# A change to a kernel

A Trainium2 kernel in raw Bass. Each change is traced through the code before it is run; then its result is given, and at the end why.

## The inputs

From the reference program:

~~~python
kernel_name = 'mk_prb_d1_jaxref_r8_d59b60'
_drawn_inputs = setup_inputs
def setup_inputs(seed: int=0):
    np.random.seed(seed)
    _w = jnp.asarray
    def _L0_attn_setup():
        import jax, jax.numpy as jnp
        import numpy as np
        N_HEADS = 16
        ROPE_BASE = 10000.0
        def _rope_tables(seq_len, d_head, dtype):
            inv_freq = 1.0 / ROPE_BASE ** (jnp.arange(0, d_head, 2, dtype=jnp.float32) / d_head)
            t = jnp.arange(seq_len, dtype=jnp.float32)
            freqs = t[:, None] * inv_freq[None, :]
            return (jnp.cos(freqs).astype(dtype), jnp.sin(freqs).astype(dtype))
        def _apply_rope(x, cos, sin):
            half = x.shape[-1] // 2
            x1, x2 = (x[..., :half], x[..., half:])
            return jnp.concatenate([x1 * cos - x2 * sin, x2 * cos + x1 * sin], axis=-1)
        key = jax.random.key(seed)
        k1, k2, k3 = jax.random.split(key, 3)
        d_model = 128
        x = jax.random.normal(k1, (2, 256, d_model), dtype=jnp.float32)
        w_qkv = jax.random.normal(k2, (d_model, 3 * d_model), dtype=jnp.float32) * d_model ** (-0.5)
        w_out = jax.random.normal(k3, (d_model, d_model), dtype=jnp.float32) * d_model ** (-0.5)
        return {'x': x, 'w_qkv': w_qkv, 'w_out': w_out}
    _L0_attn_in = _L0_attn_setup()
    def _L0_ffn_setup():
        import jax, jax.numpy as jnp
        import numpy as np
        D_MODEL = 128
        D_FF = 512
        NUM_EXPERTS = 8
        B, N = (16, 128)
        key = jax.random.key(seed)
        ks = jax.random.split(key, 7)
        s_in = 1.0 / np.sqrt(D_MODEL)
        s_ff = 1.0 / np.sqrt(D_FF)
        return {'x': jax.random.normal(ks[0], (B, N, D_MODEL), dtype=jnp.float32), 'Wr': jax.random.uniform(ks[1], (D_MODEL, NUM_EXPERTS), jnp.float32, -s_in, s_in), 'br': jax.random.uniform(ks[2], (NUM_EXPERTS,), jnp.float32, -s_in, s_in), 'W1': jax.random.uniform(ks[3], (NUM_EXPERTS, D_MODEL, D_FF), jnp.float32, -s_in, s_in), 'b1': jax.random.uniform(ks[4], (NUM_EXPERTS, D_FF), jnp.float32, -s_in, s_in), 'W2': jax.random.uniform(ks[5], (NUM_EXPERTS, D_FF, D_MODEL), jnp.float32, -s_ff, s_ff), 'b2': jax.random.uniform(ks[6], (NUM_EXPERTS, D_MODEL), jnp.float32, -s_ff, s_ff)}
    _L0_ffn_in = _L0_ffn_setup()
    _d = {'L0_attn_x': _L0_attn_in['x'], 'L0_attn_w_qkv': _L0_attn_in['w_qkv'], 'L0_attn_w_out': _L0_attn_in['w_out'], 'L0_ffn_Wr': _L0_ffn_in['Wr'], 'L0_ffn_br': _L0_ffn_in['br'], 'L0_ffn_W1': _L0_ffn_in['W1'], 'L0_ffn_b1': _L0_ffn_in['b1'], 'L0_ffn_W2': _L0_ffn_in['W2'], 'L0_ffn_b2': _L0_ffn_in['b2']}
    _x0 = _d['L0_attn_x']
    _d['L0_attn_x'] = jax.random.normal(jax.random.fold_in(jax.random.key(seed), 1), (16, 512, 128), dtype=_x0.dtype)
    del _x0
    return _d
def setup_inputs(seed=0):
    import zlib
    import numpy as np
    out = dict(_drawn_inputs(seed))
    spreads = {}
    factors = {'L0_ffn_b1': 3.023}
    for name, (base, spread) in spreads.items():
        noise = np.random.default_rng([zlib.crc32(name.encode()), seed]).standard_normal(out[name].shape)
        drawn = base * np.exp(spread * noise) if base else spread * noise
        out[name] = jnp.asarray(drawn.astype(out[name].dtype))
    for name, factor in factors.items():
        out[name] = (out[name] * factor).astype(out[name].dtype)
    return out
~~~

## The kernel

This version passes the check below. Parts that the changes do not touch are left out, as marked.

~~~python
import concourse.bass as bass
from concourse import mybir
from contextlib import ExitStack
def layernorm_attention_moe_kernel(
    nc: bass.Bass,
    x: bass.AP,
    w_qkv: bass.AP,
    w_out: bass.AP,
    Wr: bass.AP,
    br: bass.AP,
    W1: bass.AP,
    b1: bass.AP,
# ... lines 13 to 24 left out
):
# ... lines 26 to 32 left out
    B, S, D = x.shape
    E, _, F = W1.shape
    H = 16
    DH = D // H
    SCALE = float(DH) ** -0.5
    EPS = 1e-5
    TT = S // 128
    FC = F // 128
    KB = 64
    NBLK = S // KB
    PH = 4
    SLOTS = 18
    BANK = 512
    HALF_COLS = 4 * S
    RUNS = [(0, 0, 3), (1, 24, 2), (2, 40, 1)]
    M_ROW = 6 * DH
    ROWS = M_ROW + 3
    ROW_GROUP = 64
    def pieces(chunk):
# ... lines 52 to 54 left out
        return [(chunk % 2, j, 0)] + ([(chunk % 2, 8 - j, S - KB * j)] if j else [])
    PLACE = {(pp, j): (c, col) for c in range(9) for pp, j, col in pieces(c)}
    GAPS = 12
    def cluster(c):
        k = 3 * (c // 2)
# ... lines 60 to 66 stand in the diff
    def masked_after(half, group):
        return half * N_MASK // 2 + 2 * sum(GROUP_OPS[:group + 1])
# ... lines 69 to 78 left out
    def at(n_per_row, b, off, j):
        if isinstance(b, tuple):
            return b[0] * (2 * n_per_row) + ((b[1] + off) * n_per_row + j + 1)
        return min((b + off) * n_per_row + j + 1, B * n_per_row)
    def later(value):
        return not isinstance(value, int) or value > 0
# ... lines 85 to 92 left out
    with ctx:
        def sb(name, shape, dt):
            return ctx.enter_context(nc.sbuf_tensor(name, shape, dt))
        def sem(name):
            return ctx.enter_context(nc.semaphore(name))
        q_stack = [sb(f"q_stack{i}", [128, 2 * HALF_COLS], bf16) for i in range(2)]
# ... lines 99 to 101 left out
        x_in = sb("x_in", [128, TT, D], fp32)
        x_res = sb("x_res", [128, TT, D], fp32)
        out_sb = sb("out_sb", [128, TT, D], fp32)
        xnT = [sb(f"xnT{i}", [128, S], fp32) for i in range(2)]
        x_sum = sb("x_sum", [128, 1], fp32)
        stats = sb("stats", [128, TT, 6], fp32)
        mean_var = sb("mean_var", [128, TT, 2], fp32)
        var_eps = sb("var_eps", [128, TT], fp32)
        rstd = sb("rstd", [128, TT], fp32)
        minus_half = sb("minus_half", [128, TT], fp32)
        rope_a = sb("rope_a", [128, 2, S], fp32)
        rope_b = sb("rope_b", [128, 2, S], fp32)
# ... lines 114 to 120 stand in the diff
        denom = sb("denom", [128, S], fp32)
        recip = sb("recip", [128, 4 * 16], fp32)
        hT = sb("hT", [128, FC, S], fp32)
        ffn = [sb(f"ffn{i}", [128, TT, D], fp32) for i in range(2)]
        resid = sb("resid", [128, TT, D], fp32)
        w1_sb = sb("w1_sb", [128, F], fp32)
        w1_hi = sb("w1_hi", [128, F], fp32r)
# ... lines 128 to 134 left out
        xnT_hi = [sb(f"xnT_hi{i}", [128, S], fp32r) for i in range(2)]
# ... lines 136 to 142 left out
        ident = sb("ident", [128, 128], fp32)
# ... lines 144 to 146 left out
        ring_ps = [ctx.enter_context(nc.psum_tensor(f"ring_ps{i}", [128, 2 * BANK], fp32)) for i in range(3)]
        pv_ps = ctx.enter_context(nc.psum_tensor("pv_ps", [128, BANK], fp32))
        misc_ps = ctx.enter_context(nc.psum_tensor("misc_ps", [128, BANK], fp32))
# ... lines 150 to 153 left out
        w_ready = sem("w_ready")
# ... lines 155 to 158 left out
        stats_done = sem("stats_done")
        aggr_done = sem("aggr_done")
# ... lines 161 to 164 left out
        xnT_done = sem("xnT_done")
        hi_done = sem("hi_done")
        lo_done = sem("lo_done")
        w1_hi_done = sem("w1_hi_done")
# ... lines 169 to 173 left out
        expert_loaded = sem("expert_loaded")
        proj_done = sem("proj_done")
        rope_done = sem("rope_done")
# ... lines 177 to 181 left out
        parts_written = [[sem(f"{qk}_written{h}") for h in range(2)] for qk in "qk"]
        stack_loaded = [sem(f"stack_loaded{h}") for h in range(2)]
        max_mm_done = sem("max_mm_done")
        block_max_done = sem("block_max_done")
# ... lines 186 to 191 stand in the diff
        masked = sem("masked")
        v_ps_done = sem("v_ps_done")
        v_done = sem("v_done")
        pv_done = sem("pv_done")
        pv_copied = sem("pv_copied")
        pv_written = sem("pv_written")
        gathered = sem("gathered")
        recip_done = sem("recip_done")
        recip_written = sem("recip_written")
        recip_spread = sem("recip_spread")
        attn_done = sem("attn_done")
        proj_out_done = sem("proj_out_done")
        residual_done = sem("residual_done")
        out_done = sem("out_done")
        ffn1_done = sem("ffn1_done")
        relu_done = sem("relu_done")
# ... lines 208 to 219 stand in the diff
                step(b, b % 2, lambda off, b=b: 0 <= b + off < B)
        @block.sync
        def _(sp):
            sp.dma_start(x_in[:, :, :], x_v[0, :, :, :]).then_inc(x_loaded, 16)
            sp.dma_start(ident[:, :], ident_dram).then_inc(ident_loaded, 16)
# ... lines 225 to 235 left out
            for i in range(2):
                for g in range(2):
                    sp.dma_start(k_stack[i][ROW_GROUP * g + M_ROW:ROW_GROUP * g + ROWS, :],
                                 ones_dram[:, 0:2 * HALF_COLS]).then_inc(stack_const, 16)
            def write_parts(b, qk):
                split = value(sp, at(2, b, 2, qk))
                for half in range(2):
                    if qk == 0 and later(v := at(LOADS, b, 1, LOADS - 1)):
                        sp.wait_ge(stack_loaded[half], v)
                    if half == 0:
# ... lines 246 to 257 stand in the diff
                        to = slice(ROW_GROUP * g + row, ROW_GROUP * g + row + n * DH)
                        if qk == 0:
                            sp.dma_start(q_stack[par][to, cols],
                                         src[:, q_part:q_part + 1, :].to_broadcast([DH, n, HALF_COLS]))\
# ... lines 262 to 280 stand in the diff
                sp.wait_ge(const_loaded, CONSTS)
                if later(first):
                    sp.wait_ge(ffn_done, first)
# ... lines 284 to 288 left out
                sp.dma_start(w2_sb[1 - par][:, :, :], W2[e, :, :].rearrange("(c p) d -> p c d", p=128))\
                  .then_inc(expert_loaded, 16)
                with nc.allow_non_contiguous_dma(reason="a bias value per partition"):
                    sp.dma_start(b1_sb[1 - par][:, :], b1[e, :].rearrange("(c p) -> p c", p=128))\
                      .then_inc(expert_loaded, 16)
                    sp.dma_start(b2_sb[1 - par][:, :], b2[e, :].unsqueeze(0).to_broadcast([128, D]))\
                      .then_inc(expert_loaded, 16)
            def step(b, par, has):
# ... lines 297 to 321 stand in the diff
                if has(3):
                    load_experts(b, par)
            rows(sp, step)
            sp.wait_ge(stored, 16 * B)
        @block.gpsimd
        def _(pool):
            pool.memset(minus_half[:, :], -0.5).then_inc(half_ready, 1)
            pool.wait_ge(half_ready, 1)
            def fill_pads():
                pads = [(0, 8, 8, 1.0), (0, 16, 16, 0.0), (64, 0, 16, 0.0), (64, 24, 8, 1.0)]
                pool.wait_ge(rstd_done, 1)
                for n in range(8):
                    first, col, width, fill = pads[n % 4]
# ... lines 335 to 338 left out
            def diagonals(group, r):
                heads = slice(64 * r, 64 * r + 64)
# ... lines 341 to 362 left out
            def residual(b, par):
                pool.wait_ge(ffn_done, at(1, b, -1, 0))
                pool.wait_ge(res_loaded, at(16, b, -1, 15))
                if later(v := at(1, b, -2, 0)):
                    pool.wait_ge(out_done, v)
                pool.tensor_tensor(resid[:, :, :], ffn[1 - par][:, :, :], x_res[:, :, :], ALU.add)\
                    .then_inc(residual_done, 1)
# ... lines 370 to 375 stand in the diff
            def rest_of_xnT(b, par):
                pool.wait_ge(hi_done, at(1, b, 3, 0))
                pool.tensor_tensor(xnT_lo[1 - par][:, :], xnT[1 - par][:, :], xnT_hi[1 - par][:, :],
                                   ALU.subtract).then_inc(lo_done, 1)
            def normalise(b):
                pool.wait_ge(recip_spread, at(16, b, -1, 15))
                pool.tensor_tensor(numer[:, :], numer[:, :], denom[:, :], ALU.mult).then_inc(attn_done, 1)
            def rotate(b, qk):
                pool.wait_ge(rope_done, at(4, b, 2, 2 * qk + 1))
                pool.tensor_tensor(rope_a[:, qk, :], rope_a[:, qk, :], rope_b[:, qk, :], ALU.add)\
                    .then_inc(rotated, 1)
            def rest(b, qk):
                pool.wait_ge(part0_done, at(2, b, 2, qk))
                pool.tensor_tensor(rope_b[:, qk, :], rope_a[:, qk, :], parts[:, qk, 0, :], ALU.subtract)\
                    .then_inc(rest_done, 1)
            def last_part(b, qk):
                pool.wait_ge(part1_done, at(2, b, 2, qk))
                pool.tensor_tensor(parts[:, qk, 2, :], rope_b[:, qk, :], parts[:, qk, 1, :], ALU.subtract)\
# ... lines 394 to 423 stand in the diff
        @block.scalar
        def _(act):
# ... lines 426 to 428 left out
            def exp(b, k):
                act.wait_ge(scores_done, at(SLOTS, b, 0, k))
                last = k % 9 // 2
# ... lines 432 to 435 left out
            def copy_pv(b, off, half):
                act.wait_ge(pv_done, at(N_PV, b, off, 5 * half + 4))
                if half == 0 and later(v := at(32, b, off - 1, 31)):
                    act.wait_ge(pv_written, v)
                nc.scalar.activation(pv_sb[:, half, :], pv_ps[:, :], ACT.Copy).then_inc(pv_copied, 1)
            def write_pv(b, off, half):
                act.wait_ge(pv_copied, at(2, b, off, half))
# ... lines 443 to 459 stand in the diff
                  .then_inc(relu_done, 1)
            def copy_v(b, par):
# ... lines 462 to 464 left out
                for r in range(2):
                    nc.scalar.activation(
                        v_pad[1 - par][64 * r:64 * r + 64, :, :, 16 * r:16 * r + 8],
                        misc_ps[64 * r:64 * r + 64, :].rearrange("k (j p d) -> k j p d", j=NBLK, d=DH),
                        ACT.Copy).then_inc(v_done, 1)
            def copy_xnT(b, par):
                if later(v := at(1, b, 2, 0)):
                    act.wait_ge(route_ps_done, v)
# ... lines 473 to 478 stand in the diff
                if i == 0 and later(v := at(16, b, 1, 15)):
                    for half in range(2):
                        act.wait_ge(parts_written[qk][half], v)
                nc.scalar.activation(parts[:, qk, i, :], src[:, qk, :], ACT.Copy)\
# ... lines 483 to 500 stand in the diff
                        if has(2):
                            part(b, 0, 0)
                        if has(1):
                            relu(b, 1, 1 - par, 3)
# ... lines 505 to 530 stand in the diff
        @block.tensor
        def _(pe):
            pe.wait_ge(ident_loaded, 16)
            def slot_cols(half, r, pp):
                return half * HALF_COLS + (2 * r + pp) * S
            def scores(b, par, k, has):
# ... lines 537 to 546 left out
                for pp, j, col in pieces(chunk):
                    for g in range(2):
                        heads = slice(ROW_GROUP * g, ROW_GROUP * g + ROWS)
# ... lines 550 to 556 left out
            def max_scores(b, par, k, has):
# ... lines 558 to 578 left out
                for i, (pp, j, col) in enumerate(here):
                    width = S - KB * j
                    for g in range(2):
                        heads = slice(ROW_GROUP * g, ROW_GROUP * g + M_ROW)
                        for r in range(2):
                            c = slot_cols(half, r, pp)
                            last = nc.tensor.matmul(
                                max_buf(k)[64 * r:64 * r + 64, BANK * g + col:BANK * g + col + width],
                                q_stack[1 - par][heads, c + width - KB:c + width],
                                k_stack[1 - par][heads, c:c + width],
                                start=False, stop=i == n - 1, skip_group_check=True)
                last.then_inc(max_mm_done, 1)
            def pv(b, off, par, half, i):
                if i == 0:
                    pe.wait_ge(v_done, at(2, b, off, 1))
# ... lines 594 to 602 stand in the diff
                pe.wait_ge(masked, at(N_MASK, b, off, masked_after(half, i) - 1))
                for j in PV_PARTS[i]:
                    for p in range(PH):
                        ch, col = PLACE[p % 2, j]
                        col += BANK * (p // 2)
                        last = nc.tensor.matmul(pv_ps[32 * p:32 * p + 32, KB * j:S],
                                                v_pad[par][:, j, PH * half + p, :],
# ... lines 610 to 615 stand in the diff
                    pe.wait_ge(pv_copied, v)
                for r in range(2):
                    last = nc.tensor.matmul(pv_ps[32 * r:32 * r + 32, 0:KB],
                                            row_max[:, half, :, :].rearrange("q p i -> q (p i)"),
                                            ident[:, KB * r:KB * r + KB], start=True, stop=True)
                last.then_inc(maxT_done, 1)
# ... lines 622 to 625 left out
            def project(b, off, par, i):
                if i == 0 or b == -3:
                    pe.wait_ge(lo_done, at(1, b, off, 0))
                split_product(proj_bank(b, i), w_rope_hi[:, i, :], w_rope_lo[:, i, :], par).then_inc(proj_done, 1)
# ... lines 630 to 634 left out
            def ffn2(b, par):
                pe.wait_ge(relu_done, at(FC, b, 1, FC - 1))
                for t in range(TT):
                    for c in range(FC):
                        last = nc.tensor.matmul(misc_ps[:, 128 * t:128 * t + 128],
                                                hT[:, c, 128 * t:128 * t + 128], w2_sb[1 - par][:, c, :],
                                                start=(c == 0), stop=(c == FC - 1))
                last.then_inc(ffn2_done, 1)
# ... lines 643 to 670 left out
            def misc(b, par, c, has):
# ... lines 672 to 691 left out
                if c == 4 and has(2) and b != -2:
                    pe.wait_ge(relu_done, at(FC, b, 1, 3))
                    project(b, 2, par, 3)
                if c == 5 and has(1):
                    if has(2):
                        pe.wait_ge(rope_done, at(4, b, 2, 3))
# ... lines 698 to 745 stand in the diff
                    for what, k in cluster(c):
                        if what == "s" and has(0):
# ... lines 748 to 750 left out
                    if c in PV_GAP and has(PV_GAP[c][0]):
# ... lines 752 to 757 stand in the diff
            def order_weights():
                w_rope = hT[:, :, 0:D]
                dve.wait_ge(const_loaded, CONSTS)
                for qk in range(2):
# ... lines 762 to 779 left out
            def row_maxima(b, off, half):
                dve.wait_ge(block_max_done, at(SLOTS, b, off, 9 * half + 8))
                for j in range(NBLK):
                    chunk, col = PLACE[0, j]
                    n, a = NBLK - j, col // KB
                    if chunk == 8:
                        src = block_max[:, half, 8, :].rearrange("q (g p a) -> q g p a", g=2, p=2)
                    else:
                        src = block_max[:, half, chunk:chunk + 2, :].rearrange("q p (g a) -> q g p a", g=2)[:, :, :, a:a + n]
                    dst = row_max[:, half, :, NBLK - 1 - j].rearrange("q (g p) -> q g p", g=2)
                    nc.vector.tensor_reduce(dst, src, AX.X, ALU.max).then_inc(row_max_done, 1)
            def split_max(b, off, half):
                mT = pv_ps[0:64, 0:KB]
                if later(v := at(M_LOADS, b, off - 1, M_LOADS - 1)):
# ... lines 794 to 807 stand in the diff
                if later(v := at(2, b, off - 1, i // 2)):
                    dve.wait_ge(part2_done, v)
                nc.vector.tensor_tensor(dst[:, i // 2, :], proj_bank(b, i), table[:, :], ALU.mult)\
                  .then_inc(rope_done, 1)
# ... lines 812 to 827 left out
            def top_expert(b):
# ... lines 829 to 831 left out
                if later(v := at(64, b, 2, 63)):
                    dve.wait_ge(expert_loaded, v)
                nc.vector.max_index(route_idx[:, :], route_max[:, :], route[:, :]).then_inc(expert_done, 1)
# ... lines 835 to 849 stand in the diff
                for t in range(TT):
                    nc.vector.tensor_scalar(x_in[:, t, :], x_in[:, t, :], mean_var[:, t, 0:1], rstd[:, t:t + 1],
                                            ALU.subtract, ALU.mult).then_inc(xn_done, 1)
            def add_bias(b, par):
                dve.wait_ge(ffn2_done, at(1, b, 1, 0))
                if later(v := at(1, b, -1, 0)):
                    dve.wait_ge(residual_done, v)
                nc.vector.tensor_tensor(ffn[1 - par][:, :, :],
                                        misc_ps[:, :].rearrange("p (t d) -> p t d", d=D),
                                        b2_sb[1 - par][:, :].unsqueeze(1).to_broadcast([128, TT, D]),
                                        ALU.add).then_inc(ffn_done, 1)
            def add_residual(b):
                dve.wait_ge(proj_out_done, at(1, b, -1, 0))
                dve.wait_ge(residual_done, at(1, b, -1, 0))
                if later(v := at(16, b, -2, 15)):
                    dve.wait_ge(stored, v)
                nc.vector.tensor_tensor(out_sb[:, :, :], misc_ps[:, :].rearrange("p (t d) -> p t d", d=D),
# ... lines 867 to 919 stand in the diff
_OUTS = [((16, 512, 128), 'float32')]
def _constants():
# ... lines 922 to 924 left out
    S, DH, KB, MASKED = 512, 8, 64, -1e30
    ident = np.eye(128, dtype=np.float32)
# ... lines 927 to 955 left out
    args.append(nc.dram_tensor("pv_dram", (256, 512), _mybir.dt.float32, kind="Internal").ap())
# ... lines 957 to 960 left out
~~~

## The check

Each version is built for the chip and then run in the instruction-level simulator with its race detector on. The run must end, and the outputs must be finite and agree with the reference within bounds. A version can fail by a data race, a semaphore race, a deadlock, NaN or inf, wrong values, a read of memory that it has not written, or a refusal by the build. The simulator fills memory that was never written with NaN and refuses most reads of bytes that still belong to an earlier tile. The race detector takes semaphore waits and drains, with what follows from them, as order. Queue order serves between TensorE's matmuls and transposes, except in the row-tile case below; on another engine it does not order a compute instruction's write after an earlier compute instruction's read, whatever the distance. It also counts as data races, when nothing orders them, two engines on one PSUM bank and 32-partition quadrant, reads included; two matmuls from different row tiles of one tiling mode into one bank and quadrant; and two Pool instructions in which different Q7 cores both read or both write the same 16 partitions, the cores being counted from each operand's start partition. A wait on an engine's compute instruction covers its earlier compute instructions. Most reads of SBUF or PSUM bytes last written under another tensor's name are refused, padding included.

## Change 1, to the kernel above

~~~diff
--- before.py
+++ after.py
@@ -60,7 +60,7 @@
         return [("s", k), ("m", k), ("s", k + 1)] if c % 2 == 0 else [("m", k + 1), ("s", k + 2), ("m", k + 2)]
     def chunks(kind, c):
         return [k for what, k in cluster(c) if what == kind]
-    GROUP_GAP = {1: (0, 0), 2: (0, 1), 3: (0, 2), 4: (0, 3), 5: (0, 4),
+    GROUP_GAP = {1: (0, 0), 2: (0, 1), 3: (0, 2), 4: (0, 3),
                  6: (1, 0), 8: (1, 1), 9: (1, 2), 10: (1, 3), 11: (1, 4)}
     GROUP_OPS = [1, 2, 2, 2, 1]
     N_MASK = 2 * 2 * sum(GROUP_OPS)
@@ -114,7 +114,7 @@
         parts = sb("parts", [128, 2, 3, S], bf16)
         block_max = sb("block_max", [128, 2, 9, 16], fp32)
         row_max = sb("row_max", [128, 2, PH, NBLK], fp32)
-        m_rest = sb("m_rest", [64, KB], fp32)
+        m_rest = sb("m_rest", [64, 2, KB], fp32)
         m_parts = sb("m_parts", [64, 2, 3, KB], bf16)
         pv_sb = sb("pv_sb", [128, 2, S], fp32)
         numer = sb("numer", [128, S], fp32)
@@ -186,6 +186,7 @@
         row_max_done = sem("row_max_done")
         maxT_done = sem("maxT_done")
         m_split = sem("m_split")
+        m_last = sem("m_last")
         m_rows_loaded = [sem(f"m_rows_loaded{h}") for h in range(2)]
         scores_done = sem("scores_done")
         exp_done = sem("exp_done")
@@ -208,12 +209,22 @@
         ffn2_done = sem("ffn2_done")
         ffn_done = sem("ffn_done")
         stored = sem("stored")
+        turned = sem("turned")
+        last_recip = sem("last_recip")
+        last_attn = sem("last_attn")
+        turned_back = sem("turned_back")
         def proj_bank(b, i):
             return ring_ps[i // 2][:, BANK * (i % 2):BANK * (i % 2) + BANK] if b == -3 else misc_ps[:, :]
         def scores_buf(k):
             return ring_ps[2 * k % 3]
         def max_buf(k):
             return ring_ps[(2 * k + 1) % 3]
+        def m_rows(half, par, part, r):
+            col = half * HALF_COLS + 2 * S * r
+            return (q_stack[par][M_ROW + part:128:ROW_GROUP, col:col + 2 * S].rearrange("g (a q) -> g a q", q=KB),
+                    m_parts[32 * r:32 * r + 32, half, part, :])
+        tokens_ps = [ring_ps[0][:, BANK * half:BANK * half + BANK] for half in range(2)]
+        attn_ps = ring_ps[1][:, 0:BANK]
         block = ctx.enter_context(nc.Block())
         def rows(eng, step):
             for b in range(-3, B + 1):
@@ -246,12 +257,12 @@
                         sp.wait_ge(part2_done, split)
                     sp.dma_start(parts_view((q_parts_dram, k_parts_dram)[qk], half),
                                  parts[64 * half:64 * half + 64, qk, :, :]).then_inc(parts_written[qk][half], 16)
-            def load_stack(b, off, half, par, last_use, qk):
+            def load_stack(b, off, half, par, last_use, qk, groups=(0, 1)):
                 if later(last_use):
                     sp.wait_ge(scores_done, last_use)
                 sp.wait_ge(parts_written[qk][half], at(16, b, off, 15))
                 cols = slice(half * HALF_COLS, (half + 1) * HALF_COLS)
-                for g in range(2):
+                for g in groups:
                     src = (q_parts_dram, k_parts_dram)[qk][half, 0:3 * DH, g * HALF_COLS:(g + 1) * HALF_COLS]\
                         .rearrange("(c d) n -> d c n", c=3)
                     for q_part, row, n in RUNS:
@@ -262,19 +273,26 @@
                               .then_inc(stack_loaded[half], 16)
                         else:
                             sp.dma_start(k_stack[par][to, cols], src[:, 0:n, :]).then_inc(stack_loaded[half], 16)
-            def load_m_rows(b, off, half, par):
-                sp.wait_ge(m_split, at(8, b, off, 4 * half + 3))
+            def load_m_rows(b, half, par):
+                sp.wait_ge(m_last, at(2, b, 0, half))
                 for part in range(3):
                     for r in range(2):
-                        col = half * HALF_COLS + 2 * S * r
-                        sp.dma_start(q_stack[par][M_ROW + part:128:ROW_GROUP, col:col + 2 * S]
-                                     .rearrange("g (a q) -> g a q", q=KB), m_parts[32 * r:32 * r + 32, half, part, :])\
-                          .then_inc(m_rows_loaded[half], 16)
+                        sp.dma_start(*m_rows(half, par, part, r)).then_inc(m_rows_loaded[half], 16)
             def gather(b, off):
                 sp.wait_ge(pv_written, at(32, b, off, 31))
                 heads = pv_dram.rearrange("(h e d) n -> h e d n", e=2, d=DH)
                 sp.dma_start(recip[:, :], heads[:, 1, 0, :]).then_inc(gathered, 16)
                 sp.dma_start(numer[:, :], heads[:, 0, :, :]).then_inc(gathered, 16)
+            def write_recips(b):
+                heads = pv_dram.rearrange("(h e d) n -> h e d n", e=2, d=DH)
+                sp.wait_ge(recip_done, at(1, b, -1, 0))
+                sp.dma_start(heads[:, 1, 0, :], recip[:, :]).then_inc(recip_written, 16)
+            def spread_recips(b):
+                heads = pv_dram.rearrange("(h e d) n -> h e d n", e=2, d=DH)
+                sp.wait_ge(recip_written, at(16, b, -1, 15))
+                if later(v := at(1, b, -2, 0)):
+                    sp.wait_ge(attn_done, v)
+                sp.dma_start(denom[:, :], heads[:, 1, 0:1, :].to_broadcast([16, DH, S])).then_inc(recip_spread, 16)
             def load_experts(b, par):
                 first, second = value(sp, at(1, b, 1, 0)), value(sp, at(1, b, 3, 0))
                 split = value(sp, at(1, b, 2, 0)) if b != -3 else None
@@ -297,25 +315,28 @@
                 if has(1):
                     for qk in range(2):
                         load_stack(b, 1, 1, 1 - par, at(SLOTS, b, -1, 17), qk)
-                if has(-1):
+                if has(0):
+                    load_m_rows(b, 1, par)
+                if has(-1) and b != B:
                     gather(b, -1)
-                if has(0):
-                    load_m_rows(b, 0, 1, par)
-                if has(2):
-                    write_parts(b, 0)
-                    load_stack(b, 2, 0, par, at(SLOTS, b, 0, 8), 0)
-                    write_parts(b, 1)
                 if has(0):
                     if later(v := at(1, b, -1, 0)):
                         sp.wait_ge(residual_done, v)
                     sp.dma_start(x_res[:, :, :], x_v[row(b, 0), :, :, :]).then_inc(res_loaded, 16)
+                if has(2):
+                    write_parts(b, 0)
+                if has(-1) and b != B:
+                    write_recips(b)
                 if has(4):
                     sp.wait_ge(xnT_ps_done, at(1, b, 3, 0))
                     sp.dma_start(x_in[:, :, :], x_v[row(b, 4), :, :, :]).then_inc(x_loaded, 16)
+                if has(-1) and b != B:
+                    spread_recips(b)
                 if has(2):
+                    load_stack(b, 2, 0, par, at(SLOTS, b, 0, 8), 0, (0,))
+                    write_parts(b, 1)
+                    load_stack(b, 2, 0, par, at(SLOTS, b, 0, 8), 0, (1,))
                     load_stack(b, 2, 0, par, at(SLOTS, b, 0, 8), 1)
-                if has(1):
-                    load_m_rows(b, 1, 0, 1 - par)
                 if has(-1):
                     sp.wait_ge(out_done, at(1, b, -1, 0))
                     sp.dma_start(out_v[row(b, -1), :, :, :], out_sb[:, :, :]).then_inc(stored, 16)
@@ -370,6 +391,10 @@
             def deviations(b):
                 pool.wait_ge(var_done, at(1, b, 3, 0))
                 pool.tensor_tensor(rstd[:, :], var_eps[:, :], minus_half[:, :], ALU.pow).then_inc(rstd_done, 1)
+            def last_of_max(b, off, half):
+                pool.wait_ge(m_split, at(6, b, off, 3 * half + 2))
+                pool.tensor_tensor(m_parts[:, half, 2, :], m_rest[:, half, :], m_parts[:, half, 1, :], ALU.subtract)\
+                    .then_inc(m_last, 1)
             def rest_of_w1(b):
                 pool.wait_ge(w1_hi_done, at(1, b, 2, 0))
                 pool.tensor_tensor(w1_lo[:, :], w1_sb[:, :], w1_hi[:, :], ALU.subtract).then_inc(w1_lo_done, 1)
@@ -394,30 +419,36 @@
                     .then_inc(part2_done, 1)
             def step(b, par, has):
                 for c in range(GAPS):
+                    if c == 0 and has(3):
+                        deviations(b)
                     if c == 0 and has(-1):
                         residual(b, par)
+                    if c == 2 and has(0):
+                        last_of_max(b, 0, 1)
+                    if c == 5 and has(2):
+                        if b != -2:
+                            rotate(b, 1)
+                        last_part(b, 0)
+                    if c == 6 and has(2) and b != -2:
+                        rest(b, 1)
+                    if c == 6 and has(0):
+                        mask_group(b, 0, 4)
+                    if c == 7 and has(2) and b != -2:
+                        last_part(b, 1)
+                    if c in GROUP_GAP and has(0):
+                        mask_group(b, *GROUP_GAP[c])
                     if c == 1 and has(2):
                         rotate(b, 0)
-                    if c == 5 and has(2) and b != -2:
-                        rotate(b, 1)
-                    if c == 5 and has(3):
-                        deviations(b)
-                    if c == 6 and has(2):
-                        if b != -2:
-                            rest(b, 1)
-                        last_part(b, 0)
-                        if b != -2:
-                            last_part(b, 1)
-                    if c in GROUP_GAP and has(0):
-                        mask_group(b, *GROUP_GAP[c])
                     if c == 3 and has(2):
                         rest(b, 0)
-                    if c == 6 and has(2):
+                    if c == 7 and has(3):
+                        rest_of_xnT(b, par)
+                    if c == 7 and has(2):
                         rest_of_w1(b)
-                    if c == 8 and has(-1):
+                    if c == 8 and has(1):
+                        last_of_max(b, 1, 0)
+                    if c == 9 and has(-1) and b != B:
                         normalise(b)
-                    if c == 9 and has(3):
-                        rest_of_xnT(b, par)
                     if c == 7 and b == -3:
                         fill_pads()
             rows(pool, step)
@@ -443,17 +474,6 @@
                 if half == 0 and later(v := at(16, b, off - 1, 15)):
                     act.wait_ge(recip_spread, v)
                 nc.scalar.dma_start(pv_dram[128 * half:128 * half + 128, :], pv_sb[:, half, :]).then_inc(pv_written, 16)
-            def write_recips(b):
-                heads = pv_dram.rearrange("(h e d) n -> h e d n", e=2, d=DH)
-                act.wait_ge(recip_done, at(1, b, -1, 0))
-                nc.scalar.dma_start(heads[:, 1, 0, :], recip[:, :]).then_inc(recip_written, 16)
-            def spread_recips(b):
-                heads = pv_dram.rearrange("(h e d) n -> h e d n", e=2, d=DH)
-                act.wait_ge(recip_written, at(16, b, -1, 15))
-                if later(v := at(1, b, -2, 0)):
-                    act.wait_ge(attn_done, v)
-                nc.scalar.dma_start(denom[:, :], heads[:, 1, 0:1, :].to_broadcast([16, DH, S]))\
-                  .then_inc(recip_spread, 16)
             def relu(b, off, par, c):
                 act.wait_ge(ffn1_done, at(FC, b, off, c))
                 nc.scalar.activation(hT[:, c, :], misc_ps[:, :], ACT.Relu, bias=b1_sb[par][:, c:c + 1])\
@@ -473,6 +493,11 @@
                 act.wait_ge(xnT_ps_done, at(1, b, 3, 0))
                 nc.scalar.activation(xnT[1 - par][:, :], misc_ps[:, :], ACT.Identity, accum_out=x_sum[:, :])\
                   .then_inc(xnT_done, 1)
+            def load_m_rows(b, par, parts_of):
+                act.wait_ge(m_last, at(2, b, 1, 0))
+                for part in parts_of:
+                    for r in range(2):
+                        nc.scalar.dma_start(*m_rows(0, 1 - par, part, r)).then_inc(m_rows_loaded[0], 16)
             def part(b, qk, i):
                 src = rope_a if i == 0 else rope_b
                 act.wait_ge(rotated if i == 0 else rest_done, at(2, b, 2, qk))
@@ -483,18 +508,19 @@
                   .then_inc(part0_done if i == 0 else part1_done, 1)
             def step(b, par, has):
                 for c in range(GAPS):
-                    if c == 6 and has(2):
-                        part(b, 1, 0)
-                    if c == 9 and has(3):
-                        act.wait_ge(xnT_done, at(1, b, 3, 0))
-                        nc.scalar.activation(xnT_hi[1 - par][:, :], xnT[1 - par][:, :], ACT.Copy).then_inc(hi_done, 1)
+                    if c == 7:
+                        if has(3):
+                            copy_xnT(b, par)
+                        if has(2):
+                            part(b, 1, 1)
                     if has(0):
                         for k in chunks("s", c):
                             exp(b, k)
                     if c == 1:
                         if has(-1):
                             copy_pv(b, -1, 1)
-                            write_pv(b, -1, 1)
+                            if b != B:
+                                write_pv(b, -1, 1)
                         if has(1):
                             relu(b, 1, 1 - par, 2)
                     if c == 3:
@@ -505,26 +531,29 @@
                     if c == 4 and has(2):
                         part(b, 0, 1)
                     if c == 5:
-                        if has(-1):
-                            write_recips(b)
+                        if has(2):
+                            part(b, 1, 0)
                         if has(1):
                             copy_v(b, par)
-                    if c == 6:
-                        if has(-1):
-                            spread_recips(b)
-                        if has(2):
-                            part(b, 1, 1)
-                            act.wait_ge(expert_loaded, at(64, b, 2, 63))
-                            nc.scalar.activation(w1_hi[:, :], w1_sb[:, :], ACT.Copy).then_inc(w1_hi_done, 1)
                     if c == 7:
                         if has(0):
                             copy_pv(b, 0, 0)
                         if has(3):
-                            copy_xnT(b, par)
+                            act.wait_ge(xnT_done, at(1, b, 3, 0))
+                            nc.scalar.activation(xnT_hi[1 - par][:, :], xnT[1 - par][:, :], ACT.Copy)\
+                              .then_inc(hi_done, 1)
+                        if has(2):
+                            act.wait_ge(expert_loaded, at(64, b, 2, 63))
+                            nc.scalar.activation(w1_hi[:, :], w1_sb[:, :], ACT.Copy).then_inc(w1_hi_done, 1)
                     if c == 8 and has(2):
                         relu(b, 2, par, 0)
-                    if c == 9 and has(0):
-                        write_pv(b, 0, 0)
+                    if c == 9:
+                        if has(0) and b != B - 1:
+                            write_pv(b, 0, 0)
+                        if has(1):
+                            load_m_rows(b, par, (0,))
+                    if c == 10 and has(1):
+                        load_m_rows(b, par, (1, 2))
                     if c == 11 and has(2):
                         relu(b, 2, par, 1)
             rows(act, step)
@@ -594,9 +623,9 @@
                     if later(v := at(2, b, off, half - 1)):
                         pe.wait_ge(pv_copied, v)
                     if half == 0:
-                        pe.wait_ge(m_split, at(8, b, 0, 5))
+                        pe.wait_ge(m_split, at(6, b, 0, 4))
                     else:
-                        if later(v := at(8, b, 1, 1)):
+                        if later(v := at(6, b, 1, 1)):
                             pe.wait_ge(m_split, v)
                         if later(v := at(1, b, 3, 0)):
                             pe.wait_ge(route_done, v)
@@ -610,6 +639,19 @@
                                                 probs[:, ch, col:col + S - KB * j],
                                                 start=(j == 0), stop=(j == 4), skip_group_check=True)
                 last.then_inc(pv_done, 1)
+            def turn(half):
+                pe.wait_ge(pv_copied, 2 * B - 1 + half)
+                pe.wait_ge(exp_done, SLOTS * B - 2)
+                for t in range(TT):
+                    last = nc.tensor.transpose(tokens_ps[half][:, 128 * t:128 * t + 128],
+                                               pv_sb[:, half, 128 * t:128 * t + 128], ident[:, :])
+                last.then_inc(turned, 1)
+            def turn_back():
+                pe.wait_ge(exp_done, SLOTS * B)
+                pe.wait_ge(last_attn, 2)
+                for t in range(TT):
+                    last = nc.tensor.transpose(attn_ps[:, 128 * t:128 * t + 128], x_in[:, t, :], ident[:, :])
+                last.then_inc(turned_back, 1)
             def transpose_max(b, off, half):
                 pe.wait_ge(row_max_done, at(16, b, off, 8 * half + 7))
                 if later(v := at(2, b, off - 1, half)):
@@ -698,48 +740,51 @@
                     else:
                         pe.wait_ge(relu_done, at(FC, b, 1, 3))
                     project_v(par)
-                if c == 6 and has(1):
-                    pe.wait_ge(v_done, at(2, b, 1, 1))
-                    ffn2(b, par)
-                if c == 7 and has(3):
+                if c == 6 and has(3):
                     if has(1):
-                        pe.wait_ge(ffn_done, at(1, b, 1, 0))
+                        pe.wait_ge(v_done, at(2, b, 1, 1))
                     elif has(2):
                         pe.wait_ge(xnT_done, at(1, b, 2, 0))
                     transpose_x(b)
+                if c == 7 and has(1):
+                    if has(3):
+                        pe.wait_ge(xnT_done, at(1, b, 3, 0))
+                    else:
+                        pe.wait_ge(v_done, at(2, b, 1, 1))
+                    ffn2(b, par)
                 if c == 8:
                     if has(1):
                         transpose_max(b, 1, 0)
                     if has(3):
                         score_experts(b)
                     if has(2):
-                        if has(3):
+                        if has(1):
+                            pe.wait_ge(ffn_done, at(1, b, 1, 0))
+                        else:
                             pe.wait_ge(xnT_done, at(1, b, 3, 0))
-                        else:
-                            pe.wait_ge(ffn_done, at(1, b, 1, 0))
                         ffn1(b, 2, par, 0)
-                if c == 9 and has(-1):
-                    if has(2):
+                if c == 9 and has(3):
+                    if b == -3:
+                        pe.wait_ge(w_ready, 14)
+                    else:
+                        pe.wait_ge(relu_done, at(FC, b, 2, 0))
+                    for i in range(4 if b == -3 else 1):
+                        project(b, 3, 1 - par, i)
+                if c == 10 and has(-1):
+                    if has(3):
+                        pe.wait_ge(rope_done, at(4, b, 3, 0))
+                    elif has(2):
                         pe.wait_ge(relu_done, at(FC, b, 2, 0))
                     elif has(1):
                         pe.wait_ge(ffn_done, at(1, b, 1, 0))
                     else:
                         pe.wait_ge(out_done, at(1, b, -2, 0))
                     project_out(b)
-                if c == 10 and has(3):
-                    if b == -3:
-                        pe.wait_ge(w_ready, 14)
-                    elif has(-1):
+                if c == 11 and has(2):
+                    if has(-1):
                         pe.wait_ge(out_done, at(1, b, -1, 0))
                     else:
-                        pe.wait_ge(relu_done, at(FC, b, 2, 0))
-                    for i in range(4 if b == -3 else 1):
-                        project(b, 3, 1 - par, i)
-                if c == 11 and has(2):
-                    if has(3):
                         pe.wait_ge(rope_done, at(4, b, 3, 0))
-                    else:
-                        pe.wait_ge(out_done, at(1, b, -1, 0))
                     ffn1(b, 2, par, 1)
             def step(b, par, has):
                 for c in range(GAPS):
@@ -752,6 +797,11 @@
                         off, half, i = PV_GAP[c]
                         pv(b, off, par if off == 0 else 1 - par, half, i)
                     misc(b, par, c, has)
+                    if c == 11 and b == B - 1:
+                        turn(0)
+                    if c == 1 and b == B:
+                        turn(1)
+                        turn_back()
             rows(pe, step)
         @block.vector
         def _(dve):
@@ -794,14 +844,11 @@
                     dve.wait_ge(m_rows_loaded[half], v)
                 dve.wait_ge(maxT_done, at(2, b, off, half))
                 nc.vector.tensor_scalar(m_parts[:, half, 0, :], mT, -1.0, None, ALU.mult).then_inc(m_split, 1)
-                dve.wait_ge(m_split, at(8, b, off, 4 * half))
-                nc.vector.scalar_tensor_tensor(out=m_rest[:, :], in0=mT, scalar=-1.0, in1=m_parts[:, half, 0, :],
+                dve.wait_ge(m_split, at(6, b, off, 3 * half))
+                nc.vector.scalar_tensor_tensor(out=m_rest[:, half, :], in0=mT, scalar=-1.0, in1=m_parts[:, half, 0, :],
                                                op0=ALU.mult, op1=ALU.subtract).then_inc(m_split, 1)
-                dve.wait_ge(m_split, at(8, b, off, 4 * half + 1))
-                nc.vector.tensor_copy(m_parts[:, half, 1, :], m_rest[:, :]).then_inc(m_split, 1)
-                dve.wait_ge(m_split, at(8, b, off, 4 * half + 2))
-                nc.vector.tensor_tensor(m_parts[:, half, 2, :], m_rest[:, :], m_parts[:, half, 1, :],
-                                        ALU.subtract).then_inc(m_split, 1)
+                dve.wait_ge(m_split, at(6, b, off, 3 * half + 1))
+                nc.vector.tensor_copy(m_parts[:, half, 1, :], m_rest[:, half, :]).then_inc(m_split, 1)
             def rope(b, off, i):
                 dve.wait_ge(proj_done, at(4, b, off, i))
                 dst, table = ((rope_a, cosT), (rope_b, sinT))[i % 2]
@@ -835,15 +882,26 @@
             def reciprocals(b):
                 dve.wait_ge(gathered, at(32, b, -1, 31))
                 nc.vector.reciprocal(recip[:, :], recip[:, :]).then_inc(recip_done, 1)
+            def normalise_last(half):
+                if half == 0:
+                    dve.wait_ge(recip_written, 16 * (B - 1))
+                dve.wait_ge(turned, half + 1)
+                heads = tokens_ps[half].rearrange("n (t h e d) -> n t h e d", t=TT, e=2, d=DH)
+                of_half = recip[:, 32 * half:32 * half + 32].rearrange("n (t h) -> n t h", t=TT)
+                nc.vector.reciprocal(of_half, heads[:, :, :, 1, 0]).then_inc(last_recip, 1)
+                dve.wait_ge(last_recip, half + 1)
+                nc.vector.tensor_tensor(x_in[:, :, 64 * half:64 * half + 64].rearrange("n t (h d) -> n t h d", d=DH),
+                                        heads[:, :, :, 0, :], of_half.unsqueeze(3).to_broadcast([128, TT, 8, DH]),
+                                        ALU.mult).then_inc(last_attn, 1)
             def ln_stats(b, off):
                 dve.wait_ge(x_loaded, at(16, b, off, 15))
                 for t in range(TT):
                     nc.vector.bn_stats(stats[:, t, :], x_in[:, t, :]).then_inc(stats_done, 1)
-            def ln_variances(b):
+            def ln_variances(b, off):
                 for t in range(TT):
-                    dve.wait_ge(stats_done, at(TT, b, 3, t))
+                    dve.wait_ge(stats_done, at(TT, b, off, t))
                     nc.vector.bn_aggr(mean_var[:, t, :], stats[:, t, :]).then_inc(aggr_done, 1)
-                dve.wait_ge(aggr_done, at(TT, b, 3, TT - 1))
+                dve.wait_ge(aggr_done, at(TT, b, off, TT - 1))
                 nc.vector.tensor_scalar(var_eps[:, :], mean_var[:, :, 1], EPS, None, ALU.add).then_inc(var_done, 1)
             def ln_apply(b):
                 dve.wait_ge(rstd_done, at(1, b, 3, 0))
@@ -867,53 +925,59 @@
                                         resid[:, :, :], ALU.add).then_inc(out_done, 1)
             def step(b, par, has):
                 for c in range(GAPS):
-                    for n, k in enumerate(chunks("m", c)):
-                        if has(1):
+                    if has(1):
+                        for k in chunks("m", c):
                             block_maxima(b, k)
-                        if c == 5 and n == 0 and has(-1):
-                            reciprocals(b)
                     if c == 0:
+                        if b == -3:
+                            ln_stats(b, 3)
+                            ln_variances(b, 3)
                         if has(0):
                             row_maxima(b, 0, 1)
                         if has(2) and b != -2:
                             rope(b, 2, 1)
+                    if c == 11 and b == B - 1:
+                        normalise_last(0)
+                    if c == 1 and b == B:
+                        normalise_last(1)
+                        dve.wait_ge(turned_back, 1)
+                        nc.vector.tensor_copy(numer[:, :], attn_ps).then_inc(attn_done, 1)
                     if c == 2:
                         if has(0):
                             split_max(b, 0, 1)
                         if has(2) and b != -2:
                             rope(b, 2, 2)
                     if c == 4:
-                        if b == -3:
-                            ln_stats(b, 3)
                         if has(3):
-                            ln_variances(b)
+                            ln_apply(b)
                         if b == -2:
                             first_k_parts()
-                        if has(2) and b != -2:
+                        elif has(2):
                             rope(b, 2, 3)
                     if c == 6:
-                        if has(1):
-                            row_maxima(b, 1, 0)
-                        if has(3):
-                            ln_apply(b)
                         if b == -3:
                             order_weights()
-                        if has(1):
-                            add_bias(b, par)
+                        if has(-1) and b != B:
+                            reciprocals(b)
+                    if c == 7 and has(1):
+                        row_maxima(b, 1, 0)
+                        add_bias(b, par)
                     if c == 8:
                         if has(1):
                             split_max(b, 1, 0)
                         if has(3):
                             router(b)
-                    if c == 9 and has(-1):
-                        add_residual(b)
+                    if c == 9 and has(3):
+                        for i in range(4 if b == -3 else 1):
+                            rope(b, 3, i)
                     if c == 10:
                         if has(3):
-                            for i in range(4 if b == -3 else 1):
-                                rope(b, 3, i)
                             top_expert(b)
                         if has(4):
                             ln_stats(b, 4)
+                            ln_variances(b, 4)
+                        if has(-1):
+                            add_residual(b)
             rows(dve, step)
 _INS = ['L0_attn_x', 'L0_attn_w_qkv', 'L0_attn_w_out', 'L0_ffn_Wr', 'L0_ffn_br', 'L0_ffn_W1', 'L0_ffn_b1',
         'L0_ffn_W2', 'L0_ffn_b2']
~~~

### Trace

1. Hunks in order.
 - GROUP_GAP loses key 5; `m_rest` becomes [64, 2, KB] (+256 bytes per partition).
 - New semaphores `m_last`, `turned`, `last_recip`, `last_attn`, `turned_back`; views `tokens_ps` (ring_ps[0], both banks) and `attn_ps` (ring_ps[1], first bank).
 - SP: `load_stack` takes `groups`; half-1 m rows wait on `m_last`; gather, write_recips and spread_recips run on SP and skip b == B; the order changes.
 - Pool: `last_of_max`; deviations at c 0; group (0,4) at c 6; rest_of_xnT at c 7.
 - ACT: recip DMAs removed, half-0 m-row DMAs added, parts and copy_xnT moved, the last batch's write_pv dropped.
 - PE: m_split counted by 6; `turn`, `turn_back`; transpose_x, ffn2, project and project_out shifted.
 - DVE: three-step split_max, `normalise_last`, ln_variances one row early, ropes, maxima and bias shifted.

2. m_split counts. Row b: c 2 `split_max(b, 0, 1)` raises 6b+3 to 6b+6; c 8 `split_max(b, 1, 0)` raises 6b+6 to 6b+9. `last_of_max` waits at(6,b,off,3*half+2): 6b+6 and 6b+9. Pool raises m_last to 2b+2, then 2b+3; SP waits 2b+2 and ACT waits at(2,b,1,0) = 2b+3. PE's pv waits 6b+5 and 6b+8, each the second operation, the last of the three that reads pv_ps. All counts agree.

3. May DVE overwrite `m_rest[:, half]` or pool overwrite `m_parts[:, half, 2]` too early? Next batch, DVE first waits `m_rows_loaded[half]`, whose DMAs were issued after m_last, so pool's reads are done. Pool's write follows m_split, hence that same wait.

4. ACT's m-row DMAs into q_stack[1 - par], half 0: do scores of batch b-1 still read those rows? m_last follows m_split, maxT_done and a PE instruction of row b, c 8. PE matmuls complete in program order, so the row b-1 scores are over. Half 0 counts come from ACT alone and half 1 from SP alone.

5. SP order in row b, in part: m_last (pool c 2), pv_written (ACT c 1), residual_done (pool c 0), part2_done (pool c 5), recip_done (DVE c 6), xnT_ps_done (PE c 6), recip_written, attn_done b-2, part2_done again (pool c 7), out_done (DVE c 10). ACT at c 9 waits recip_spread, which needs nothing later than c 7. DVE's ln_stats at c 10 needs x_loaded, issued before any wait on out_done. No cycle.

6. Layer norm a row early. b=-3: c 0 makes var_done 1; c 10 makes stats_done 5..8 and var_done 2. Row -2 deviations waits at(1,-2,3,0)=2. Does bn_aggr at c 10 overwrite mean_var while ln_apply still reads it? ln_stats waits x_loaded, SP issued that load after xnT_ps_done, and PE's transpose follows xn_done. var_eps is safe because ln_apply waited rstd_done. rstd's rewrite waits var_done of a DVE operation behind that same chain. In the last rows `has(4)` guards the call.

7. Parts pipeline. Pool: rotate 0 (c 1), rest 0 (c 3), rotate 1 then last_part 0 (c 5), rest 1 (c 6), last_part 1 (c 7). ACT: part(0,1) c 4, part(1,0) c 5, part(1,1) c 7. Each semaphore still counts qk 0, then qk 1. At c 6 pool waits on ACT's c 5 copy, which needs the c 5 scores issued ahead of pv. The pool now masks (0,4) then (1,0), which keeps masked counts in group order.

8. b=-2 puts first_k_parts on DVE at c 4, and it may need ACT's part(1,1), now behind copy_xnT. Could that lock? copy_xnT needs transpose_x, which needs xn_done; DVE issues `ln_apply(b)` before `first_k_parts()` at c 4. It closes. The body of first_k_parts is left out.

9. misc_ps chain in a middle row: project_v, then transpose_x after v_done; ffn2 after xnT_done; ffn1 chunk 0 after ffn_done; project after relu_done chunk 0; project_out after rope_done at(4,b,3,0); ffn1 chunk 1 after out_done. Every wait names the last reader of the bank. Edges: b=-2 ffn1 waits xnT_done; b=-2..0 at c 11 waits rope_done, since has(3) holds and has(-1) does not; b=B-3 project_out waits relu_done; b=B-2 waits ffn_done; b=B-1 and B wait out_done of the batch before.
 hT: relu chunk 0 at c 8 follows ffn1_done, itself behind ffn2 on PE. rope_a in row b, c 9: `part2_done` for the previous batch's qk is waited.
 xnT[1-par]: copy_xnT waits on transpose_x, behind PE's uses for batch b+1.

10. The last batch. ACT copies half 0 at row B-1, c 7: pv_copied = 2B-1; `turn(0)` waits 2B-1. ring_ps[0] was last used by scores k=15 (30 % 3 = 0); its exp is number 18(B-1)+16 = 18B-2, the value waited for. Slots 16 and 17 use ring 2 and ring 1, so their exps touch other banks. `turn_back` uses ring 1 and waits exp_done 18B. The increment line of exp is left out; one per slot fits the use of SLOTS.

11. Layout. Transposing pv_sb[:, half, 128t:128t+128] gives token rows and columns (h e d), 8*2*8 = 128, the order of pv_dram's `(h e d) n`. Index e=1 holds the sums, e=0 the numerators. The product lands in x_in[:, t, 64*half + 8h + d]; the second transpose gives rows (h d) and columns 128t+n, exactly gather's numer layout. All 512 columns of pv_ps are written at j=0, pads included. DVE's tensor_tensor has one PSUM input, and the outputs are fp32 in SBUF.

12. Hazards there. recip: `recip_written` 16*(B-1) is reached by row B-1's write, so the DMA's read is over; the reciprocal is waited through last_recip. x_in: its final load and transposes precede `turned` through PE order. Does DVE's read of ring 0 bank 0 meet PE's turn(1)? That writes bank 1. attn_ps is written only after last_attn 2. numer: turned_back follows project_out of B-2, which waited on pool's attn_done; DVE's increment thus comes after pool's B-1 increments, so no waiter can confuse them.

13. Dropped work at the end: pv_written totals 32(B-1), and copy_pv at B-1 waits exactly 32(B-1). recip_spread totals 16(B-1); write_pv at B-1 for half 1 of B-2 needs no more. In row B, normalise, reciprocals and gather are all off, and attn_done reaches B for project_out. SP then waits out_done B, supplied at DVE c 10 after residual_done B from pool c 0. PE's turn(1) stands after the c 1 pv slot; the PV_GAP table is left out, though ACT's copy at c 1 implies pv is issued by then.

14. recip DMAs on SP: write after recip_done, spread after recip_written 16b, denom guarded by attn_done b-2. The next gather's write of recip follows SP's recip_written wait. numer's overwrite follows pv_written, from a pv_done that PE raised after project_out of the row before.

15. No fault was found. The riskiest new access is turn(0) writing ring_ps[0] while exps run; `pe.wait_ge(exp_done, SLOTS * B - 2)` closes it. What remains is the left-out lines. The forecast is a pass.

Verdict before the run: it passes the check (chance of passing: 80 in 100).

### Result

The version passed the check. It also gave the right result on a Trainium2 chip.

## Why change 1 passed

A near version deadlocked:

~~~text
DeadlockException: Deadlock detected!
simulate(): machine quiescent with 21 timeline(s) still parked — deadlock:
  Core 0: PE is stuck at I-14297 (Matmult, kernel.py:691): attn_done (Sem158) is 15 and must be >= 16. Everything found on this core that adds to it has run; PL I-3428 (TensorTensor, kernel.py:401) is the last in program order.
  Core 0: PL is stuck at I-16187 (EventSemaphore, just after kernel.py:383): barrier_Pool_Activation_PE_DVE_SP_gather (Sem96) is 1 and must be >= 4. SP I-16184 (Drain, just after kernel.py:336) would add 1, but comes 2 instructions after I-1517, where SP is stuck; 2 more instructions would add to it.
[cut]
~~~

From that version to this one (the hunks that bear on the fault; 2 others are left out):

~~~diff
--- before.py
+++ after.py
@@ -634,4 +640,17 @@
                                                 start=(j == 0), stop=(j == 4), skip_group_check=True)
                 last.then_inc(pv_done, 1)
+            def turn(half):
+                pe.wait_ge(pv_copied, 2 * B - 1 + half)
+                pe.wait_ge(exp_done, SLOTS * B - 2)
+                for t in range(TT):
+                    last = nc.tensor.transpose(tokens_ps[half][:, 128 * t:128 * t + 128],
+                                               pv_sb[:, half, 128 * t:128 * t + 128], ident[:, :])
+                last.then_inc(turned, 1)
+            def turn_back():
+                pe.wait_ge(exp_done, SLOTS * B)
+                pe.wait_ge(last_attn, 2)
+                for t in range(TT):
+                    last = nc.tensor.transpose(attn_ps[:, 128 * t:128 * t + 128], x_in[:, t, :], ident[:, :])
+                last.then_inc(turned_back, 1)
             def transpose_max(b, off, half):
                 pe.wait_ge(row_max_done, at(16, b, off, 8 * half + 7))
@@ -779,4 +798,9 @@
                         pv(b, off, par if off == 0 else 1 - par, half, i)
                     misc(b, par, c, has)
+                    if c == 11 and b == B - 1:
+                        turn(0)
+                    if c == 1 and b == B:
+                        turn(1)
+                        turn_back()
             rows(pe, step)
         @block.vector
@@ -859,4 +883,15 @@
                 dve.wait_ge(gathered, at(32, b, -1, 31))
                 nc.vector.reciprocal(recip[:, :], recip[:, :]).then_inc(recip_done, 1)
+            def normalise_last(half):
+                if half == 0:
+                    dve.wait_ge(recip_written, 16 * (B - 1))
+                dve.wait_ge(turned, half + 1)
+                heads = tokens_ps[half].rearrange("n (t h e d) -> n t h e d", t=TT, e=2, d=DH)
+                of_half = recip[:, 32 * half:32 * half + 32].rearrange("n (t h) -> n t h", t=TT)
+                nc.vector.reciprocal(of_half, heads[:, :, :, 1, 0]).then_inc(last_recip, 1)
+                dve.wait_ge(last_recip, half + 1)
+                nc.vector.tensor_tensor(x_in[:, :, 64 * half:64 * half + 64].rearrange("n t (h d) -> n t h d", d=DH),
+                                        heads[:, :, :, 0, :], of_half.unsqueeze(3).to_broadcast([128, TT, 8, DH]),
+                                        ALU.mult).then_inc(last_attn, 1)
             def ln_stats(b, off):
                 dve.wait_ge(x_loaded, at(16, b, off, 15))
@@ -902,4 +937,10 @@
                         if has(2) and b != -2:
                             rope(b, 2, 1)
+                    if c == 11 and b == B - 1:
+                        normalise_last(0)
+                    if c == 1 and b == B:
+                        normalise_last(1)
+                        dve.wait_ge(turned_back, 1)
+                        nc.vector.tensor_copy(numer[:, :], attn_ps).then_inc(attn_done, 1)
                     if c == 2:
                         if has(0):
~~~

The easiest place to break is `attn_done`. The change runs pool's `normalise` only for `c == 9 and has(-1) and b != B`, so pool increments it in rows 1 to 15, to 15. `project_out` in row B still needs 16, the value `at(1, b, -1, 0)` gives there. The missing increment now comes from DVE: `nc.vector.tensor_copy(numer[:, :], attn_ps).then_inc(attn_done, 1)`, after `normalise_last(1)` and the wait on `turned_back`.

The near version lacks exactly that path. Its message says so: PE stuck at I-14297, "attn_done (Sem158) is 15 and must be >= 16", with pool's I-3428 the last instruction in program order that adds to it. The rule comes from the code and the message: a wait whose count is not yet reached ends only if some instruction that can still run supplies the rest.

The path itself cannot stall. `turn(0)` needs `pv_copied` 2B-1 = 31 and `exp_done` 18B-2 = 286, both given in row B-1. `turn(1)` needs 32, from ACT's c 1 copy in row B. `turn_back` needs `last_attn` 2. PE reaches all of them before `project_out` at c 10. The same `exp_done` waits keep PE off score banks that ACT still reads, and `turned_back` follows PE's earlier `project_out`, so `numer` is free.

The trace in hindsight. The forecast was right. Step 13 decided it, with steps 10 and 12: `attn_done` reaches B through DVE's copy, and the counts 2B-1 and 18B-2 are correct for B = 16. Step 14's "denom guarded by attn_done b-2" holds only if b-2 names the batch; read as a count, like the 16b beside it, it is wrong, since `at(1, b, -2, 0)` is b-1, the count that batch b-2 gives. The trace named three points that rested on lines left out: one `exp_done` increment per slot (step 10), the `PV_GAP` table (step 13) and the body of `first_k_parts` (step 8). The pass shows that none of them caused a deadlock or a reported race in this program.

To carry over. When a change takes the last iteration's work off one engine and gives it to another path, recount the final value of every semaphore that the removed work raised against the last waiter, and check that the new path's own waits can be met before that waiter in its queue.
